# A change to a kernel

A Trainium2 kernel in raw Bass. Each change is traced through the code before it is run; then its result is given, and at the end why.

## The inputs

From the reference program:

~~~python
kernel_name = 'mk_adaln_d4_jaxref_r8_5e1dcc'
~~~

The reference program's inputs, by name, type and shape:

~~~text
L0_attn_hidden_states: float32 [4, 512, 256]
L0_attn_conv_w: float32 [8192, 1, 4]
L0_attn_w_qkv: float32 [256, 8192]
L0_attn_w_z: float32 [256, 4096]
L0_attn_w_b: float32 [256, 32]
L0_attn_w_a: float32 [256, 32]
L0_attn_w_out: float32 [4096, 256]
L0_attn_dt_bias: float32 [32]
L0_attn_A_log: float32 [32]
L0_attn_norm_w: float32 [128]
L0_ffn_gate_w: float32 [16, 256]
L0_ffn_w1: bfloat16 [16, 176, 256]
L0_ffn_w2: bfloat16 [16, 256, 176]
L0_ffn_w3: bfloat16 [16, 176, 256]
L0_ffn_sw1: bfloat16 [352, 256]
L0_ffn_sw2: bfloat16 [256, 352]
L0_ffn_sw3: bfloat16 [352, 256]
L0_c: float32 [4, 256]
L0_wmod: float32 [256, 1536]
L1_attn_wq: float32 [256, 3072]
L1_attn_wkv_a: float32 [256, 128]
L1_attn_kv_norm_w: float32 [64]
L1_attn_wkv_b: float32 [64, 4096]
L1_attn_wo: float32 [2048, 256]
L1_ffn_wq_gate: int32 [704, 256]
L1_ffn_s_gate: float32 [704]
L1_ffn_wq_up: int32 [704, 256]
L1_ffn_s_up: float32 [704]
L1_ffn_wq_down: int32 [256, 704]
L1_ffn_s_down: float32 [256]
L1_c: float32 [4, 256]
L1_wmod: float32 [256, 1536]
L2_attn_Wq_w: float32 [256, 256]
L2_attn_Wq_b: float32 [256]
L2_attn_Wo_w: float32 [256, 256]
L2_attn_Wo_b: float32 [256]
L2_attn_rms_w: float32 [256]
L2_ffn_select_weight: float32 [8, 256, 8]
L2_ffn_select_mean_diff: float32 [8, 256]
L2_ffn_imp_center: float32 [8]
L2_ffn_imp_slope: float32 [8]
L2_ffn_lora_update: float32 [8, 256, 8]
L2_ffn_lora_degen: float32 [8, 256, 8]
L2_ffn_bias_w: float32 [8, 256]
L2_ffn_debias_w: float32 [8, 256]
L2_c: float32 [4, 256]
L2_wmod: float32 [256, 1536]
L3_attn_Wq: float32 [256, 256]
L3_attn_Wk: float32 [256, 256]
L3_attn_Wv: float32 [256, 256]
L3_attn_Wo: float32 [256, 256]
L3_ffn_W1: float32 [1024, 256]
L3_ffn_W2: float32 [256, 1024]
L3_ffn_W3: float32 [1024, 256]
L3_c: float32 [4, 256]
L3_wmod: float32 [256, 1536]
~~~

## The kernel

This version passes the check below. Parts that the changes do not touch are left out, as marked.

~~~python
from contextlib import ExitStack
import numpy as np
import concourse.bass as bass
from concourse import mybir
ALU = mybir.AluOpType
ACT = mybir.ActivationFunctionType
AX_X = mybir.AxisListType.X
F32 = mybir.dt.float32
BF16 = mybir.dt.bfloat16
I32 = mybir.dt.int32
P = 128
NB, S, D = 4, 512, 256
# ... lines 13 to 15 left out
HALF = P // 2
# ... lines 17 to 37 left out
class Phase:
# ... lines 39 to 49 left out
    def clear(self):
        ids = sorted(s.num for s in self.sems)
        start = ids[0]
        for a, b in zip(ids, ids[1:] + [None]):
# ... lines 54 to 104 left out
def modulations(k, later):
    nc, d = k.nc, k.dram
    with Phase(nc, "mod") as ph:
# ... lines 108 to 121 left out
        with nc.Block() as block:
# ... lines 123 to 136 left out
            def _(act):
# ... lines 138 to 140 left out
                def broadcast(l):
                    for kk in range(KD):
                        for b in range(NB):
                            last = act.activation(cbc[:, l, kk, b, :], k.ones[:, :], ACT.Copy,
# ... lines 145 to 147 left out
                for l in range(LAYERS):
                    if l + 1 < LAYERS:
                        broadcast(l + 1)
                    for n in range(4):
                        act.wait_ge(gates, 4 * l + n + 1)
                        after(act, gates_kept, 4 * (l - 1) + n + 1)
                        act.activation(raw[:, n, :], k.bank[1 + n][:, :], ACT.Copy, scale=4.0).then_inc(raw_s, 1)
# ... lines 155 to 391 left out
HEADS = range(RPH)
# ... lines 393 to 402 left out
def delta_pipeline(k, ph, gates, rates):
# ... lines 404 to 426 left out
    kkm = sb("kkm", [P, NB, P])
# ... lines 428 to 431 left out
    inj, et, vs, ttb = per("inj"), per("et"), per("vs"), per("ttb")
# ... lines 433 to 435 left out
    c0, c_odd, c_even, off = small("c0"), small("c_odd"), small("c_even"), small("off")
    turn = [sb(f"turned{j}", [P, 4, NB, HALF]) for j in HEADS]
# ... lines 438 to 440 left out
    names = """ar_in t_flip t_vt t_ks t_z t_qs t_pu t_ku t_yt a_ct a_c a_inv a_t11 a_xs a_u12 a_vs a_zs a_ms a_yt
        v_et v_u v_t v_w v_t0 v_x0 v_u2 v_qs v_o v_y v_s v_y2 p_in p_nt p_pt p_sd""".split()
    hs = [{n: sem(f"{n}{j}") for n in names} for j in HEADS]
# ... lines 444 to 446 left out
    halves = (slice(0, HALF), slice(HALF, P))
    LO, HI = halves
    TS, CT, EYE = (3, 0, 2, 0, 2, 0), 1, 3
    MOVED = (slice(1, 4, 2), slice(0, 2), slice(1, 3), slice(0, 2))
    T_AT = (1, 0, 1, 0, 0)
    def power(i, j):
        return c0[j] if i == 0 else c_odd[j] if i % 2 else c_even[j]
    def target(j, p):
        return halves[p if j == 0 else 1 - p]
# ... lines 456 to 476 left out
    def pow_bank(j):
        return bank[S_BANK[j]][:, 0:NB * HALF].rearrange("p (b n) -> p b n", b=NB)
    def turn_bank(j):
        return bank[Q_BANK[j]][:, :].rearrange("p (b a n) -> p b a n", b=NB, a=2)
# ... lines 481 to 507 left out
        if m == 0:
            pe.wait_ge(s["v_cv"], count(q, V_ITEMS))
        elif m == 4:
            pe.wait_ge(s["a_sq"], turned(q, NC))
        else:
            pe.wait_ge(s["a_z"], 2 * NC * q + m)
        for i in range(2):
            for kk in range(KD):
                last = pe.matmul(bank[PJ_B][:, i * D:(i + 1) * D],
                                 k.hT[:, kk, 2 * (m % 2) + i, m // 2 * P:(m // 2 + 1) * P],
                                 wvz[:, kk, RPH * DH:], start=(kk == 0), stop=(kk == KD - 1))
        last.then_inc(s["t_zp"], 1)
    def turn_kq(pe, q, n):
        if n == 0:
            after(pe, s["a_z"], 2 * NC * q + 4)
            pe.wait_ge(s["a_si"], count(q, V_ITEMS + K_ITEMS))
        if n == NC:
            after(pe, s["a_z"], 2 * NC * q + 8)
            pe.wait_ge(s["a_si"], count(q, ITEMS))
        after(pe, s["a_sq"], turned(q, n) if n % NC or q < 0 else 0)
        f = key if n < NC else query
        each_turned(pe, PJ_B, lambda b: f((q + 1) % 2, n % NC, b)).then_inc(s["t_kq"], 1)
    def rec_free(pe, t, j):
        if t >= 0 and t % NC:
            pe.wait_ge(hs[j]["v_s"], open_chunks(t))
        elif t >= 0:
            pe.wait_ge(hs[j]["v_o"], carried(t))
    def kk_prod(pe, t):
        rec_free(pe, t, 0)
        par, c = next_par(t), next_chunk(t)
        each(pe, R_BANK[0], lambda b: key(par, c, b), lambda b: key(par, c, b)).then_inc(s["t_kk"], 1)
    def qk_prod(pe, t):
        rec_free(pe, t, 1)
        par, c = next_par(t), next_chunk(t)
        each(pe, R_BANK[1], lambda b: key(par, c, b), lambda b: query(par, c, b)).then_inc(s["t_qk"], 1)
    def flip(pe, t):
        for j in HEADS:
            after(pe, hs[j]["v_u"], t)
            after(pe, hs[j]["a_u12"], t)
            for b in range(NB):
                for p in halves:
                    last = pe.matmul(pow_bank(j)[p, b, :], c0[j][p, b, :], turn[j][p, EYE, b, :], start=True, stop=True)
            last.then_inc(hs[j]["t_flip"], 1)
    def next_power(pe, t, i):
        for j in HEADS:
            pe.wait_ge(hs[j]["a_ct"], 5 * t + i + 1)
            after(pe, hs[j]["a_c"], 4 * t + i if i else 0)
        for b in range(NB):
            for p in range(2):
                for j in HEADS:
                    last = pe.matmul(pow_bank(j)[target(j, p), b, :], turn[j][halves[p], CT, b, :], power(i, j)[halves[p], b, :],
                                     start=True, stop=True)
        last.then_inc(s["t_c"], 1)
    def next_turned(pe, t, i):
        for j in HEADS:
            if i:
                pe.wait_ge(hs[j]["v_t"], 5 * t + i)
            else:
                after(pe, hs[j]["a_xs"], t)
        for b in range(NB):
            for p in range(2):
                for j in HEADS:
                    if i < 4:
                        out, moved = turn_bank(j)[target(j, p), b, :, :], turn[j][halves[p], MOVED[i], b, :]
                    else:
                        out, moved = turn_bank(j)[target(j, p), b, T_AT[i], :], turn[j][halves[p], TS[i], b, :]
                    last = pe.matmul(out, power(i, j)[halves[p], b, :], moved, start=True, stop=True)
        last.then_inc(s["t_q"], 1)
    def inverse(pe, t):
        for j in HEADS:
# ... lines 578 to 586 stand in the diff
                for j in HEADS:
                    last = pe.matmul(pow_bank(j)[target(j, p), b, :], turn[j][halves[p], TS[5], b, :], c_odd[j][halves[p], b, :],
                                     start=True, stop=True)
        last.then_inc(s["t_inv"], 1)
    def corner_left(pe, t):
# ... lines 592 to 606 stand in the diff
        if c == 0:
            pe.wait_ge(s["a_si"], count(t // NC, V_ITEMS))
        after(pe, s["v_acc"], t)
        each_turned(pe, R_BANK[j], lambda b: vr[:, j, b, c * P:(c + 1) * P]).then_inc(hs[j]["t_vt"], 1)
    def ks(pe, t, j):
        par, c = rec_par(t), rec_chunk(t)
        pe.wait_ge(hs[j]["a_vs"], t + 1)
        after(pe, hs[j]["v_s"], open_chunks(t - 1))
        each(pe, R_BANK[j], lambda b: key(par, c, b), lambda b: St[j][:, b, :]).then_inc(hs[j]["t_ks"], 1)
    def z_prod(pe, t, j):
        h, c = hs[j], rec_chunk(t)
        if c:
            pe.wait_ge(h["v_x0"], carried(t))
        else:
            pe.wait_ge(h["a_vs"], t + 1)
        after(pe, h["a_u12"], t)
        src = x0[j] if c else vs[j]
        each(pe, R_BANK[j], lambda b: ttb[j][:, b, :], lambda b: src[:, b, :]).then_inc(h["t_z"], 1)
    def qs(pe, t, j):
        par, c = rec_par(t), rec_chunk(t)
        pe.wait_ge(hs[j]["a_zs"], t + 1)
        each(pe, R_BANK[j], lambda b: query(par, c, b), lambda b: St[j][:, b, :]).then_inc(hs[j]["t_qs"], 1)
    def pu(pe, t, j):
        h = hs[j]
        pe.wait_ge(h["a_zs"], t + 1)
        if rec_chunk(t):
            pe.wait_ge(h["v_qs"], carried(t))
        after(pe, h["p_pt"], t)
        each(pe, R_BANK[j], lambda b: pto[j][:, b, :], lambda b: zz[j][:, b, :]).then_inc(h["t_pu"], 1)
    def ku(pe, t, j):
        h, par, c = hs[j], rec_par(t), rec_chunk(t)
        pe.wait_ge(h["v_u2"], open_chunks(t))
        if c:
            pe.wait_ge(h["v_o"], carried(t))
        else:
            pe.wait_ge(h["v_y"], t + 1)
        each(pe, R_BANK[j], lambda b: kt[:, par, c, b, :], lambda b: x0[j][:, b, :]).then_inc(h["t_ku"], 1)
    def y_turn(pe, t, j, more=True):
        h = hs[j]
        pe.wait_ge(h["v_y2"], t + 1)
        if more:
            pe.wait_ge(s["a_qk"] if j else s["v_kk"], t + 1)
        each_turned(pe, R_BANK[j], lambda b: yy[j][:, b, :]).then_inc(h["t_yt"], 1)
    def w_out(pe, t, j):
        c = rec_chunk(t)
        for i in HEADS: pe.wait_ge(hs[i]["a_yt"], t + 1)
        if c == 0:
            pe.wait_ge(s["p_wb"], t // NC + 1)
        for b in range(NB):
            last = pe.matmul(bank[R_BANK[b // 2]][:, (b % 2) * D:(b % 2 + 1) * D], ww[j][:, b, :],
                             wob[:, j, b, :], start=(j == 0 and b % 2 == 0), stop=(j == RPH - 1 and b % 2 == 1),
                             skip_group_check=True)
        if j == RPH - 1:
            last.then_inc(s["t_wo"], 1)
    def tensor_stage(pe, t):
        q, a = t // NC, t % NC
        old = rec_chunk(t) > 0
        flip(pe, t)
        if a == 0: project(pe, q, 0)
        if a == 1: project_z(pe, q, 0)
        if a == 2: project(pe, q, 12)
        if a == 3: project_z(pe, q, 6)
        for j in HEADS: v_turn(pe, t, j)
        next_power(pe, t, 0)
        next_turned(pe, t, 0)
        if old:
            for j in HEADS: ks(pe, t, j)
        if a == 0: project(pe, q, 1)
        if a == 1: project(pe, q, 8)
        if a == 2: project(pe, q, 13)
# ... lines 677 to 702 left out
        if a == 3: turn_kq(pe, q, 6)
        next_power(pe, t, 4)
        next_turned(pe, t, 4)
        if a:
            for j in HEADS: ku(pe, t, j)
        if a == 0:
            project(pe, q, 5)
            project(pe, q, 6)
        if a == 1: project_z(pe, q, 3)
        if a == 2:
            turn_kq(pe, q, 2)
            turn_kq(pe, q, 3)
        if a == 3: turn_kq(pe, q, 7)
        inverse(pe, t)
        kk_prod(pe, t)
        qk_prod(pe, t)
        if a == 1: project(pe, q, 11)
        if a == 2: project_z(pe, q, 4)
        corner_left(pe, t)
        for j in HEADS: y_turn(pe, t, j)
        if a == 0: project(pe, q, 7)
        if a == 2: project_z(pe, q, 5)
        corner(pe, t)
        for j in HEADS: w_out(pe, t, j)
    def tap(act, q, n):
        N = count(q, n)
        act.wait_ge(s["t_pj"], N + 1)
        if n % NB == 0 and n < V_ITEMS:
            act.wait_ge(hs[n // NB]["t_vt"], NC * q + 1)
        if n == V_ITEMS and q >= 0:
            for j in HEADS: act.wait_ge(hs[j]["t_ks"], carried(NC * q))
        if n == V_ITEMS + K_ITEMS and q >= 0:
            for j in HEADS: act.wait_ge(hs[j]["t_qs"], carried(NC * q))
        act.activation(raw(q, n), pj_bank(n), ACT.Copy, scale=taps(n)[:, TAPS - 1:TAPS]).then_inc(s["a_pj"], 1)
    def silu(act, q, n):
        N = count(q, n)
        act.wait_ge(s["v_cv"], N + 1)
        act.activation(raw(q, n), raw(q, n), ACT.Silu).then_inc(s["a_si"], 1)
    def silu_z(act, q, m):
        act.wait_ge(s["t_zp"], 2 * NC * q + m + 1)
        for j in HEADS: after(act, hs[j]["v_y"], NC * q + m // 2)
        out = zs[:, m // 2 % 2, 2 * (m % 2):2 * (m % 2) + 2, :, :].rearrange("p b j n -> p (b j n)")
        act.activation(out, bank[PJ_B][:, :], ACT.Silu).then_inc(s["a_z"], 1)
    def squares(act, q, n):
        par, N = (q + 1) % 2, turned(q, n)
        act.wait_ge(s["t_kq"], N + 1)
        if n < NC - 1:
            act.activation(kt[:, par, n, :, :], b4(PJ_B), ACT.Copy)
        if q >= 0:
            act.wait_ge(s["t_wo"], NC * q + (2 if n < NC else 3))
        after(act, s["v_ss"], N - 1)
        act.activation(ww[n % 2][:, :, :], b4(PJ_B), ACT.Square).then_inc(s["a_sq"], 1)
    def v_scaled(act, t, j):
        h, par, c = hs[j], rec_par(t), rec_chunk(t)
        act.wait_ge(h["t_vt"], t + 1)
        if c == 0:
            after(act, s["p_vec"], t // NC)
        after(act, h["t_z"], t)
        after(act, h["v_x0"], carried(t - 1))
        for b in range(NB):
            last = act.activation(vs[j][:, b, :], bank[R_BANK[j]][:, b * P:(b + 1) * P], ACT.Copy,
                                  scale=vsc[:, par, c, b:b + 1])
        last.then_inc(h["a_vs"], 1)
    def turned_start(act, t, j):
        act.wait_ge(hs[j]["t_flip"], t + 1)
        act.activation(turn[j][:, CT, :, :], pow_bank(j), ACT.Copy).then_inc(hs[j]["a_ct"], 1)
    def keep_power(act, t, i, j):
        act.wait_ge(s["t_c"], 5 * t + i + 1)
        act.activation(power(i + 1, j)[:, :, :], pow_bank(j), ACT.Copy).then_inc(hs[j]["a_c"], 1)
    def keep_turned(act, t, i, j):
        act.wait_ge(s["t_q"], 5 * t + i + 1)
# ... lines 774 to 792 stand in the diff
        act.activation(qkm[:, :, :], b4(R_BANK[1]), ACT.Copy).then_inc(s["a_qk"], 1)
    def z_copy(act, t, j):
        h = hs[j]
        act.wait_ge(h["t_z"], t + 1)
        after(act, h["t_pu"], t)
        after(act, h["v_u2"], open_chunks(t - 1))
        act.activation(zz[j][:, :, :], b4(R_BANK[j]), ACT.Copy).then_inc(h["a_zs"], 1)
    def mean_sq(act, t, j):
        h = hs[j]
        act.wait_ge(h["v_y"], t + 1)
        after(act, s["p_rho"], t)
        for b in range(NB):
            last = act.activation(zz[j][:, b, :], yy[j][:, b, :], ACT.Square, accum_out=ms[:, j, b:b + 1])
        last.then_inc(h["a_ms"], 1)
    def y_copy(act, t, j):
        q, a = t // NC, t % NC
        act.wait_ge(hs[j]["t_yt"], t + 1)
        if a > 1:
            act.wait_ge(s["v_ss"], turned(q, NC if a == 2 else 2 * NC))
        act.activation(ww[j][:, :, :], b4(R_BANK[j]), ACT.Copy).then_inc(hs[j]["a_yt"], 1)
    def scalar_stage(act, t):
        q, a = t // NC, t % NC
        for j in HEADS: turned_start(act, t, j)
        for j in HEADS: v_scaled(act, t, j)
        if a == 0: tap(act, q, 0)
        if a == 1: silu_z(act, q, 0)
        if a == 2: tap(act, q, 12)
        if a == 3: silu_z(act, q, 6)
        for j in HEADS: keep_power(act, t, 0, j)
        for j in HEADS: keep_turned(act, t, 0, j)
        if a == 0: tap(act, q, 1)
        if a == 1: tap(act, q, 8)
        if a == 2: tap(act, q, 13)
        if a == 3: silu_z(act, q, 7)
        for j in HEADS: keep_power(act, t, 1, j)
        for j in HEADS: keep_turned(act, t, 1, j)
        for j in HEADS: z_copy(act, t, j)
        if a == 0:
            silu(act, q, 0)
            tap(act, q, 2)
        if a == 1: silu_z(act, q, 1)
        if a == 2:
            silu(act, q, 12)
            squares(act, q, 0)
        if a == 3: squares(act, q, 4)
        for j in HEADS: keep_power(act, t, 2, j)
        for j in HEADS: keep_turned(act, t, 2, j)
        if a == 0:
            silu(act, q, 1)
            tap(act, q, 3)
        if a == 1:
            silu(act, q, 8)
            tap(act, q, 9)
        if a == 2:
            silu(act, q, 13)
            tap(act, q, 14)
        if a == 3: squares(act, q, 5)
        for j in HEADS: keep_power(act, t, 3, j)
        for j in HEADS: keep_turned(act, t, 3, j)
        if a == 0:
            silu(act, q, 2)
            tap(act, q, 4)
        if a == 1:
            silu(act, q, 9)
            silu_z(act, q, 2)
            tap(act, q, 10)
        if a == 2:
            silu(act, q, 14)
            squares(act, q, 1)
            tap(act, q, 15)
# ... lines 863 to 931 left out
    def kk_mask(dve, t):
        dve.wait_ge(s["t_kk"], order(t) + 1)
        for j in HEADS: after(dve, hs[j]["p_nt"], t + 1)
        dve.tensor_tensor(kkm[:, :, :], b4(R_BANK[0]), mask_bc(k.neglt[:, :], NB), ALU.mult).then_inc(s["v_kk"], 1)
    def decay(dve, t, j):
# ... lines 937 to 939 left out
        after(dve, h["p_nt"], t + 1)
        after(dve, h["p_pt"], t + 1)
        dve.tensor_tensor_scan(et[j][:, :, :].rearrange("p b n -> p (b n)"), ar[j][:, :],
                               inj[j][:, :, :].rearrange("p b n -> p (b n)"), 0.0, ALU.mult, ALU.add)\
            .then_inc(h["v_et"], 1)
    def start_power(dve, t, j):
# ... lines 946 to 949 left out
        for half in halves:
            last = dve.tensor_tensor(c0[j][half, :, :], kkm[half, :, half], et[j][half, :, half], ALU.mult)
        last.then_inc(h["v_u"], 1)
    def grow(dve, t, i, j):
# ... lines 954 to 957 left out
        old, new, add = turn[j][:, TS[i], :, :], turn[j][:, TS[i + 1], :, :], turn_bank(j)[:, :, T_AT[i], :]
        if i == 0 or j == 0:
            last = dve.tensor_tensor(new, old, add, ALU.add)
        else:
            for p in range(2):
                last = dve.tensor_tensor(new[halves[1 - p]], old[halves[p]], add[halves[1 - p]], ALU.add)
        last.then_inc(h["v_t"], 1)
    def last_factor(dve, t, j):
        dve.wait_ge(s["t_c"], 5 * t + 5)
        dve.tensor_tensor(c_odd[j][:, :, :], pow_bank(j), turn[j][:, EYE, :, :], ALU.add).then_inc(hs[j]["v_w"], 1)
# ... lines 968 to 1017 left out
        for i in range(2):
            x = k.x[:, 2 * i:2 * i + 2, c, :]
            last = dve.tensor_tensor(x, x, bank[R_BANK[i]][:, :].rearrange("p (b n) -> p b n", b=2), ALU.add)
        last.then_inc(s["v_acc"], 1)
    def vector_stage(dve, t):
        q, a = t // NC, t % NC
        old = rec_chunk(t) > 0
        if a == 0: convolve(dve, q, 0)
        if a == 1: scaled_out(dve, q)
        if a == 2: convolve(dve, q, 12)
        for j in HEADS: grow(dve, t, 0, j)
        if old:
            for j in HEADS: rhs(dve, t, j)
        if a == 0: convolve(dve, q, 1)
        if a == 1: convolve(dve, q, 8)
        if a == 2: convolve(dve, q, 13)
        for j in HEADS: grow(dve, t, 1, j)
        if a == 0: convolve(dve, q, 2)
        if a:
            for j in HEADS: update(dve, t, j)
        for j in HEADS: grow(dve, t, 2, j)
        if a == 2: norms(dve, q, 0)
        if a == 3: norms(dve, q, 4)
        if old:
            for j in HEADS: q_state(dve, t, j)
        if a == 0: convolve(dve, q, 3)
        if a == 1: convolve(dve, q, 9)
        if a == 2: convolve(dve, q, 14)
        if a == 3: norms(dve, q, 5)
        for j in HEADS: grow(dve, t, 3, j)
        for j in HEADS: output(dve, t, j)
        if a == 2: norms(dve, q, 1)
        if a == 3: norms(dve, q, 6)
        for j in HEADS: last_factor(dve, t, j)
        for j in HEADS: grow(dve, t, 4, j)
        if a == 0: convolve(dve, q, 4)
        if a == 1: convolve(dve, q, 10)
        if a == 2: convolve(dve, q, 15)
        if a:
            for j in HEADS: state(dve, t, j)
        for j in HEADS: normed(dve, t, j)
        if a == 2:
            norms(dve, q, 2)
            norms(dve, q, 3)
            key_vectors(dve, q)
        if a == 3:
            norms(dve, q, 7)
            query_vectors(dve, q)
        if a == 0: convolve(dve, q, 5)
        for j in HEADS: decay(dve, t, j)
        kk_mask(dve, t)
        for j in HEADS: start_power(dve, t, j)
        if a == 0:
            convolve(dve, q, 6)
            convolve(dve, q, 7)
        if a == 1: convolve(dve, q, 11)
        collect(dve, t)
    def next_gates(pool, q, kh):
        par = (q + 1) % 2
        pool.tensor_copy(cg[:, par, :, :, :, :].rearrange("p j i c b -> p (j i c b)"),
                         gates[:, bass.ds(RPH * kh, RPH), :, :, :].rearrange("p j i c b -> p (j i c b)"))\
            .then_inc(s["p_cg"], 1)
    def injected(pool, t, j):
        after(pool, hs[j]["v_et"], t)
        if next_chunk(t) == 0:
            pool.wait_ge(s["v_vec"], 7 * (max(t // NC, 0) + 1))
        pool.tensor_tensor(inj[j][:, :, :], mask_bc(k.ident[:, :], NB), row_bc(R[:, next_par(t), j, next_chunk(t), :], P),
                           ALU.mult).then_inc(hs[j]["p_in"], 1)
    def off_diagonal(pool, t, j):
        h = hs[j]
# ... lines 1088 to 1094 stand in the diff
        after(pool, h["v_et"], t)
        pool.wait_ge(h["t_pu"], t + 1)
        pool.tensor_tensor(pto[j][:, :, :], qkm[:, :, :], et[j][:, :, :], ALU.mult).then_inc(h["p_pt"], 1)
    def faded(pool, t, j):
        h, par, c = hs[j], rec_par(t), rec_chunk(t)
        after(pool, h["v_s"], open_chunks(t - 1))
        pool.wait_ge(h["t_qs"], carried(t))
        pool.tensor_tensor(St[j][:, :, :], St[j][:, :, :], row_bc(cg[:, par, j, 4, c, :], P), ALU.mult)\
            .then_inc(h["p_sd"], 1)
    def rms(pool, t):
        par, c = rec_par(t), rec_chunk(t)
        for j in HEADS: pool.wait_ge(hs[j]["a_ms"], t + 1)
        if c == 0:
            after(pool, s["v_q"], 2 * (t // NC))
            after(pool, s["p_fh"], t // NC)
        for j in HEADS: after(pool, hs[j]["v_y2"], t)
        pool.tensor_tensor(rho[:, 0, :, :], ms[:, :, :], mask_bc(f2[:, par, c, :], RPH), ALU.mult).then_inc(s["p_r"], 1)
        pool.wait_ge(s["p_r"], 3 * t + 1)
        pool.tensor_scalar(rho[:, 0, :, :], rho[:, 0, :, :], 1.0e-6, None, ALU.add).then_inc(s["p_r"], 1)
        pool.wait_ge(s["p_r"], 3 * t + 2)
        pool.tensor_tensor(rho[:, 1, :, :].rearrange("p j b -> p (j b)"), rho[:, 0, :, :].rearrange("p j b -> p (j b)"),
                           k.nhalf[:, 0:RPH * NB], ALU.pow).then_inc(s["p_r"], 1)
        pool.wait_ge(s["p_r"], 3 * t + 3)
        pool.tensor_tensor(rho[:, 2, :, :], rho[:, 1, :, :], mask_bc(fh[:, par, c, :], RPH), ALU.mult).then_inc(s["p_rho"], 1)
    fl = lambda v: v.rearrange("p c b -> p (c b)")
    def value_scale(pool, q):
        par, n = (q + 1) % 2, max(q, 0)
        pool.wait_ge(s["v_sse"], 2 * n + 1)
        pool.tensor_tensor(fl(vsc[:, par, :, :]), fl(sse[:, par, 0, :, :]), k.phalf[:, :], ALU.pow).then_inc(s["p_vec"], 1)
    def query_scale(pool, q):
        par, n = (q + 1) % 2, max(q, 0)
        pool.wait_ge(s["v_sse"], 2 * n + 2)
        pool.tensor_tensor(fl(fh[:, par, :, :]), fl(sse[:, par, 1, :, :]), k.nhalf[:, 0:NB * NC], ALU.pow)\
            .then_inc(s["p_fs"], 1)
        pool.wait_ge(s["p_fs"], n + 1)
        pool.tensor_scalar(fl(fh[:, par, :, :]), fl(fh[:, par, :, :]), DH ** -0.5, None, ALU.mult)\
            .then_inc(s["p_fh"], 1)
    def gated_out(pool, q):
        pool.wait_ge(s["v_wo"], q + 1)
        pool.wait_ge(s["t_wo"], NC * q + 1)
        for j in HEADS:
            last = pool.tensor_tensor(wob[:, j, :, :], mask_bc(wo[:, j, :], NB), k.gate[:, 0, :, :], ALU.mult)
        last.then_inc(s["p_wb"], 1)
    def pool_stage(pool, t, kh):
        q, a = t // NC, t % NC
        inner = 0 < rec_chunk(t) < NC - 1
        if a == 1: gated_out(pool, q)
        if a == 2: next_gates(pool, q, kh + q + 1)
# ... lines 1143 to 1148 stand in the diff
        rms(pool, t)
        if a == 3: query_scale(pool, q)
    zeroed = (*ttb, *pto, *x0, *zz, *ww, *yy, *vs, *St, *et, zs, wob, vsc, fh, f2, nG, cg, rec, vr)
    with nc.Block() as block:
        @block.sync
        def _(sp):
            sp.dma_start(wkq[:, :, :], d["L0_wkq"][0]).then_inc(s["kq_in"], 16)
            sp.dma_start(ckq[:, :, :], d["L0_ckq"][0]).then_inc(s["kq_in"], 16)
            sp.dma_start(wvz[:, :, :], d["L0_wvz"][0]).then_inc(s["vz_in"], 16)
            sp.dma_start(cv[:, :, :], d["L0_cv"][0]).then_inc(s["vz_in"], 16)
            sp.dma_start(nw[:, :], d["L0_attn_norm_w"].unsqueeze(1)).then_inc(s["vz_in"], 16)
            for j in HEADS:
                sp.dma_start(turn[j][:, EYE, :, :], d["idstack"]).then_inc(s["vz_in"], 16)
            for j in HEADS:
                sp.dma_start(ar[j][:, :], rates[0, j, 0].partition_broadcast(P)).then_inc(hs[j]["ar_in"], 16)
            sp.wait_ge(s["t_pj"], K_ITEMS + Q_ITEMS)
            sp.wait_ge(s["v_cv"], K_ITEMS + Q_ITEMS)
            sp.dma_start(wkq[:, :, :], d["L0_wkq"][1]).then_inc(s["kq_in"], 16)
            sp.dma_start(ckq[:, :, :], d["L0_ckq"][1]).then_inc(s["kq_in"], 16)
            sp.wait_ge(s["vz_in"], 16 * 5)
            sp.wait_ge(s["kq_in"], 16 * 4)
            for j in HEADS: sp.wait_ge(hs[j]["ar_in"], 16)
        @block.tensor
        def _(pe):
            pe.wait_ge(s["kq_in"], 32)
            for n in range(V_ITEMS, ITEMS):
                project(pe, -1, n)
            for n in range(2 * NC):
                turn_kq(pe, -1, n)
            kk_prod(pe, -1)
            qk_prod(pe, -1)
        @block.scalar
        def _(act):
            act.wait_ge(s["kq_in"], 32)
            for n in range(V_ITEMS, ITEMS):
                tap(act, -1, n)
                silu(act, -1, n)
            act.wait_ge(s["init_s"], len(zeroed))
            for n in range(2 * NC):
                squares(act, -1, n)
            qk_copy(act, -1)
        @block.vector
        def _(dve):
            for n in range(V_ITEMS, ITEMS):
                convolve(dve, -1, n)
            for n in range(2 * NC):
                norms(dve, -1, n)
            dve.wait_ge(s["init_s"], len(zeroed))
            key_vectors(dve, -1)
            query_vectors(dve, -1)
            for j in HEADS: decay(dve, -1, j)
            kk_mask(dve, -1)
            for j in HEADS: start_power(dve, -1, j)
        @block.gpsimd
        def _(pool):
            for v in zeroed:
                pool.memset(v[tuple([slice(None)] * len(v.shape))], 0.0).then_inc(s["init_s"], 1)
            pool.memset(kq[:, 1, :, :, S - P:], 0.0)
            pool.memset(gates[:, KH * RPH:, :, :, :], 0.0)
            pool.wait_ge(s["init_s"], len(zeroed))
            next_gates(pool, -1, 0)
            for j in HEADS: injected(pool, -1, j)
            value_scale(pool, -1)
            query_scale(pool, -1)
    ph.clear()
    with nc.Fori(0, KH - ROUND + 1, ROUND) as kh:
        with nc.Block() as block:
            @block.sync
            def _(sp):
                for t in range(STAGES):
# ... lines 1219 to 1345 left out
def expert_mlp(k, tag, tiles, up, shares, w2):
    nc = k.nc
    LAG = 2
    with Phase(nc, tag) as ph:
# ... lines 1350 to 1361 left out
        with nc.Block() as block:
# ... lines 1363 to 1385 left out
            def _(act):
                def high(n):
                    act.wait_ge(hid_s, n + 1)
                    after(act, down_s, n - LAG)
                    act.activation(slot(n)[:, 0, :], hid[:, n % 2, :], ACT.Copy).then_inc(high_s, 1)
                def middle(n):
                    act.wait_ge(rest_s, n + 1)
                    act.activation(slot(n)[:, 1, :], rest[:, n % 2, :], ACT.Copy).then_inc(mid_s, 1)
# ... lines 1394 to 1432 left out
def experts(k):
# ... lines 1434 to 1436 left out
    with Phase(nc, "moe") as ph:
# ... lines 1438 to 1440 left out
        hs = ph.sb("h_split", [P, 3, KD, NB, S], BF16)
        shT = ph.sb("sharesT", [P, NB, S], BF16)
        with Phase(nc, "route") as p2:
# ... lines 1444 to 1467 left out
            with nc.Block() as block:
# ... lines 1469 to 1486 left out
                def _(act):
# ... lines 1488 to 1490 left out
                    act.activation(idb[:, :], k.ident[:, :], ACT.Copy).then_inc(cst, 1)
                    for i in range(2):
                        act.activation(part(0, i), hv(i), ACT.Copy).then_inc(hi_s, 1)
                    for i in range(2):
                        act.wait_ge(r_s, i + 1)
                        act.activation(part(1, i), rest[:, 0, :, :], ACT.Copy).then_inc(mid_s, 1)
                    for i in range(2):
                        act.wait_ge(turned, i + 1)
                        act.activation(shT[:, 2 * i:2 * i + 2, :].rearrange("p b n -> p (b n)"), bankb(i), ACT.Copy)\
# ... lines 1500 to 1588 left out
def hadamard_mlp(k):
    nc, d = k.nc, k.dram
    with Phase(nc, "hmlp") as ph:
        w = ph.sb("w", [P, KD, 2, HID3])
        dw = ph.sb("dw", [P, NH3, D])
        with Phase(nc, "fwht") as p2:
# ... lines 1595 to 1602 left out
            with nc.Block() as block:
# ... lines 1604 to 1628 left out
                def _(act):
                    for i in range(NH3 // 2):
                        act.wait_ge(turned, i + 1)
                        act.activation(dw[:, 2 * i:2 * i + 2, :].rearrange("p m n -> p (m n)"), k.bank[i][:, :], ACT.Copy,
# ... lines 1633 to 1635 left out
def attend(k, tag, heads, group, qT, kT, values, oT, blocks=None):
    nc = k.nc
    with Phase(nc, tag) as ph:
# ... lines 1639 to 1660 left out
        with nc.Block() as block:
            @block.tensor
            def _(pe):
# ... lines 1664 to 1671 left out
                def turn(h, t):
# ... lines 1673 to 1678 left out
                def weigh_pair(h):
# ... lines 1680 to 1683 left out
                    for j in range(NC):
                        for i in (h, h + 1):
                            head = order[i]
                            at = head % group * own // wide * wide
                            heads_here = wide // own
                            last = pe.matmul(bank[6 + g % 2][at:at + wide, j * P:S], values(head, j, at, wide), pt[:, i % 4, j, j * P:S],
# ... lines 1690 to 1694 left out
                for h in range(heads + 3):
                    for t in range(NC + lead):
# ... lines 1697 to 1700 left out
                        if t >= lead and 1 <= h <= heads:
                            turn(h - 1, t - lead)
# ... lines 1703 to 1767 left out
            def _(act):
# ... lines 1769 to 1778 left out
                def keep(h, t):
# ... lines 1780 to 1782 left out
                    act.activation(pt[:, h % 4, 0:t + 1, t * P:(t + 1) * P],
                                   bank[4 + t % 2][:, 0:keys(t)].rearrange("p (j n) -> p j n", n=P), ACT.Copy).then_inc(kept, 1)
                for h in range(heads + 3):
# ... lines 1786 to 1790 left out
                    if h >= 3 and (h - 1) % group == 0:
                        g = (h - 1) // group - 1
                        act.wait_ge(summed, group // 2 * (g + 1))
                        act.activation(oT[:, g, :], bank[6 + g % 2][:, :], ACT.Copy).then_inc(out, 1)
# ... lines 1795 to 1823 left out
def latent_attention(k):
    nc, d = k.nc, k.dram
    HG = 2
    with Phase(nc, "mla") as ph:
# ... lines 1828 to 1834 left out
        with Phase(nc, "absorb") as p2:
# ... lines 1836 to 1846 left out
            with nc.Block() as block:
# ... lines 1848 to 1864 left out
                def _(act):
                    for i in range(4):
                        act.wait_ge(q_s, i + 1)
                        for kk in range(KD):
                            last = act.activation(wA[:, kk, 4 * i:4 * i + 4, 0:RANK],
                                                  k.bank[i][:, kk * 4 * RANK:(kk + 1) * 4 * RANK].rearrange("p (h n) -> p h n", h=4),
                                                  ACT.Copy)
                        last.then_inc(kept, 1)
                    for i in range(4):
                        act.wait_ge(v_s, i + 1)
                        act.activation(wvo[:, 2 * i:2 * i + 2, :].rearrange("p g n -> p (g n)"), k.bank[4 + i][:, :], ACT.Copy)\
# ... lines 1876 to 1895 left out
        with nc.Fori(0, NB) as b:
            with Phase(nc, "mla_prep") as p2:
                names = "ht kv raw sq sse rs nrm nw rot rots lat kt ktt vps qa qx qn qs qc qd".split()
                s = {n: p2.sem(n) for n in names}
                with nc.Block() as block:
# ... lines 1901 to 1927 left out
                    def _(act):
                        act.wait_ge(s["kv"], 1)
                        act.activation(raw[:, :, :].rearrange("p t n -> p (t n)"), k.bank[0][:, :], ACT.Copy).then_inc(s["raw"], 1)
# ... lines 1931 to 1935 left out
                        for h in range(H1):
                            act.wait_ge(s["qa"], h + 1)
                            act.activation(q[0:RANK, h, :], k.bank[2 + h % 4][0:RANK, :], ACT.Copy, scale=SC).then_inc(s["qn"], 1)
                        act.wait_ge(s["kt"], 1)
                        act.activation(kT[:, :], k.bank[1][:, :], ACT.Copy).then_inc(s["ktt"], 1)
                        act.wait_ge(s["lat"], 1)
                        for i in range(2):
                            act.activation(vp[:, i, :, i * RANK:(i + 1) * RANK], kv[:, :, 0:RANK], ACT.Copy).then_inc(s["vps"], 1)
# ... lines 1944 to 1985 left out
def head_values(act, vp, src, done):
    n = P // DK2
    for t in range(NC):
        for g in range(KD):
            dst = vp[:, t, g * n * P:g * n * P + n * (P + DK2)].rearrange("p (h n) -> p h n", h=n)[:, :, 0:DK2]
            last = act.activation(dst, src(t, g).rearrange("p (h n) -> p h n", h=n), ACT.Copy)
# ... lines 1992 to 1998 left out
def rotary_prep(k, w, keys, values):
    nc, d = k.nc, k.dram
    G = P // DK2
    with Phase(nc, "rot_prep") as ph:
# ... lines 2003 to 2016 left out
        with nc.Block() as block:
# ... lines 2018 to 2062 left out
            def _(act):
                for s in range(NB + 1):
                    if s < NB:
                        for i in range(2):
# ... lines 2067 to 2069 left out
                            act.activation(htok[:, s % 2, 2 * i:2 * i + 2, :].rearrange("p t d -> p (t d)"), bank[i][:, :],
                                           ACT.Copy).then_inc(tok, 1)
# ... lines 2072 to 2076 left out
                    if s > 0:
                        b = s - 1
                        for kk in range(KD):
                            act.wait_ge(xt, KD * b + kk + 1)
                            after(act, qp, 2 * KD * (b - 1))
                            act.activation(xnT[:, b % 2, kk, :], bank[2 + kk][:, :], ACT.Copy, scale=w["rms"][:, kk:kk + 1])\
# ... lines 2083 to 2089 left out
                        for i in range(2):
                            act.wait_ge(vt, 2 * b + i + 1)
                            act.activation(values[:, b, 2 * i:2 * i + 2, :, 0:DK2].rearrange("p t h n -> p (t h) n"),
                                           bank[2 + i][:, :].rearrange("p (h n) -> p h n", n=DK2), ACT.Copy).then_inc(vts, 1)
# ... lines 2094 to 2129 left out
def rotary_attend(k, w, keys, values):
    nc = k.nc
    with Phase(nc, "rot_att") as ph:
# ... lines 2133 to 2147 left out
        for G in range(NG + 4):
            if 1 <= G <= NG:
                users.append(("turn", G - 1))
# ... lines 2151 to 2159 left out
        def ring_free(pe, u):
# ... lines 2161 to 2164 left out
            if before[0] == "turn":
# ... lines 2166 to 2172 left out
        with nc.Block() as block:
            @block.tensor
            def _(pe):
                def scores(G, st):
                    for i in range(HPG):
                        after(pe, maxed, nth(G, st, i) - HPG)
                        at = 0
                        rows = keys[32 * i:32 * (i + 1), G, :]
                        for t in SCORE_TILES[st]:
                            pe.matmul(bank[i][:, at:at + (t + 1) * P], rows[:, t * P:(t + 1) * P], rows[:, 0:(t + 1) * P],
                                      start=(at == 0), stop=False, skip_group_check=True)
                            at += (t + 1) * P
                    for i in range(HPG):
                        at = 0
                        for t in SCORE_TILES[st]:
                            at += (t + 1) * P
                            last = pe.matmul(bank[i][:, at - P:at], k.ident_h[:, :], k.causal_h[:, :], start=False,
                                             stop=(t == SCORE_TILES[st][-1]), skip_group_check=True)
                        last.then_inc(scored, 1)
                def turn_max(G):
                    pe.wait_ge(maxed, nth(G, 2, HPG - 1))
                    ring_free(pe, ("turn", G))
                    for t in range(NC):
                        last = pe.transpose(ring(("turn", G))[:, t * P:(t + 1) * P], mx[:, G % 2, t, :], k.ident[:, :])
                    last.then_inc(turned, 1)
                def turned_scores(G, first):
                    pe.wait_ge(shifted, G + 1)
                    for n in range(first, first + RING):
# ... lines 2201 to 2203 left out
                        at = 0
                        r = slice(32 * i, 32 * (i + 1))
                        for j in TURNED_TILES[st]:
                            last = pe.matmul(ring(u)[:, at:at + (NC - j) * P], keys[r, G, j * P:(j + 1) * P],
                                             own[r, G % 2, j * P:S], start=(at == 0), stop=(j == TURNED_TILES[st][-1]),
                                             skip_group_check=True)
                            at += (NC - j) * P
# ... lines 2211 to 2268 left out
            def _(dve):
                def maximum(G, st):
                    for i in range(HPG):
                        dve.wait_ge(scored, nth(G, st, i))
                        after(dve, turned, G - 1)
                        at, col = 0, 32 * i + DK2
                        for t in SCORE_TILES[st]:
                            last = dve.tensor_reduce(mx[:, G % 2, t, col:col + 1], bank[i][:, at:at + (t + 1) * P], AX_X,
                                                     ALU.max, negate=True)
                            at += (t + 1) * P
                        last.then_inc(maxed, 1)
                def shift(G):
                    dve.wait_ge(turned, G + 1)
                    after(dve, scoredT, 3 * HPG * (G - 1))
                    dve.scalar_tensor_tensor(own[:, G % 2, :], keys[:, G, :], w["rows"][:, 0:1], ring(("turn", G))[:, :],
# ... lines 2284 to 2315 left out
            def _(act):
                def exponent(G, n):
# ... lines 2318 to 2320 left out
                    at, width = (0, 512, 1024)[st], (512, 512, 256)[st]
                    act.activation(e[:, G % 2 * HPG + i, at:at + width], ring(("exp", G, st, i))[:, 0:width], ACT.Exp,
                                   scale=DK2 ** -0.5).then_inc(expd, 1)
                def take(G):
                    act.wait_ge(weighed, G + 1)
                    after(act, back, G - 1)
                    act.activation(raw[:, G % 2, :], bank[7][:, :], ACT.Copy).then_inc(taken, 1)
                def keep_out(b):
                    after(act, projected, 2 * b)
                    for kk in range(KD):
                        act.wait_ge(turned_out, KD * b + kk + 1)
                        act.activation(oT[:, kk, :], ring(("kept", b, kk))[:, :], ACT.Copy).then_inc(kept, 1)
# ... lines 2333 to 2378 left out
def block_prepare(k, w, keys, queries, values):
    nc = k.nc
    with Phase(nc, "blk_prep") as ph:
        projected, evicted, vproj, vkept = (ph.sem(n) for n in ("projected", "evicted", "vproj", "vkept"))
        bank = k.bank
        with nc.Block() as block:
# ... lines 2385 to 2415 left out
            def _(act):
                for b in range(NB):
                    for i in range(2):
                        act.wait_ge(vproj, 2 * b + i + 1)
                        act.activation(values[:, b, 2 * i:2 * i + 2, :, :].rearrange("p t h n -> p (t h n)"), bank[i][:, :],
                                       ACT.Copy).then_inc(vkept, 1)
        ph.clear()
def block_attend(k, w, keys, queries, values):
# ... lines 2424 to 2426 left out
    with Phase(nc, "blk_att") as ph:
# ... lines 2428 to 2440 left out
        doing = {n: (lambda G, lag=lag: 0 <= G - lag < NG) for n, lag in
                 (("score", 0), ("turn", 1), ("first", 1), ("sum", 2), ("second", LAG), ("weigh", LAG + 1))}
        batch_out = lambda G: (G - LAG - 5) // HPG if G >= LAG + 5 and (G - LAG - 5) % HPG == 0 else None
        slots, users = {}, []
        for G in rounds:
            if doing["turn"](G):
                users.append(("turn", G - 1))
# ... lines 2448 to 2459 left out
        def ring_free(pe, u):
# ... lines 2461 to 2464 left out
            if before[0] == "turn":
# ... lines 2466 to 2472 left out
        with nc.Block() as block:
            @block.tensor
            def _(pe):
                def scores(G, st):
                    for i in range(HPG):
                        after(pe, maxed, nth(G, HPG * st + i) - HPG)
                        at = 0
                        r = slice(32 * i, 32 * (i + 1))
                        for t in SCORE_TILES[st]:
                            pe.matmul(bank[i][:, at:at + (t + 1) * P], queries[r, G, t * P:(t + 1) * P],
                                      keys[r, G, 0:(t + 1) * P], start=(at == 0), stop=False, skip_group_check=True)
                            at += (t + 1) * P
                    for i in range(HPG):
                        at = 0
                        for t in SCORE_TILES[st]:
                            at += (t + 1) * P
                            last = pe.matmul(bank[i][:, at - P:at], k.ident_h[:, :], k.blockneg_h[:, :], start=False,
                                             stop=(t == SCORE_TILES[st][-1]), skip_group_check=True)
                        last.then_inc(scored, 1)
                def turn_max(G):
                    pe.wait_ge(maxed, nth(G, 3 * HPG - 1))
                    ring_free(pe, ("turn", G))
                    for t in range(NC):
                        last = pe.transpose(ring(("turn", G))[:, t * P:(t + 1) * P], mx[:, G % 2, t, :], k.ident[:, :])
                    last.then_inc(turned, 1)
                def turned_scores(which, done, G, first):
                    for n in range(first, first + RING):
# ... lines 2500 to 2502 left out
                        at = 0
                        r = slice(32 * i, 32 * (i + 1))
                        for j in TURNED_TILES[st]:
                            last = pe.matmul(ring(u)[:, at:at + (NC - j) * P], keys[r, G, j * P:(j + 1) * P],
                                             queries[r, G, j * P:S], start=(at == 0), stop=(j == TURNED_TILES[st][-1]),
                                             skip_group_check=True)
                            at += (NC - j) * P
# ... lines 2510 to 2547 left out
                for G in rounds:
                    first, second = doing["first"](G), doing["second"](G)
                    if doing["turn"](G): turn_max(G - 1)
# ... lines 2551 to 2565 left out
            def _(dve):
                def maximum(G, st):
                    for i in range(HPG):
                        dve.wait_ge(scored, nth(G, HPG * st + i))
                        after(dve, turned, G - 1)
                        at, col = 0, 32 * i + DK2
                        for t in SCORE_TILES[st]:
                            blocks = (t + 1) * P // BLOCK
                            last = dve.tensor_reduce(mx[:, G % 2, t, col:col + blocks],
                                                     inner(bank[i][:, at:at + (t + 1) * P]), AX_X, ALU.max, negate=True)
                            at += (t + 1) * P
                        last.then_inc(maxed, 1)
                def shift(G):
                    dve.wait_ge(scored, 3 * HPG * (G + 1))
                    dve.tensor_tensor(queries[:, G, :], queries[:, G, :], w["seen"][:, :], ALU.add).then_inc(hidden, 1)
                    dve.wait_ge(hidden, G + 1)
                    dve.wait_ge(turned, G + 1)
                    dve.tensor_tensor(queries[:, G, :], queries[:, G, :], ring(("turn", G))[:, :], ALU.add).then_inc(shifted, 1)
# ... lines 2584 to 2605 left out
                for G in rounds:
                    if doing["turn"](G): shift(G - 1)
# ... lines 2608 to 2614 left out
            def _(act):
                def exponent(which, G, n):
                    first = which == "first"
                    st, i = divmod(n, HPG)
                    at, width = (0, 512, 1024)[st], (512, 512, 256)[st]
                    act.wait_ge(scored1 if first else scored2, nth(G, n))
                    after(act, summed if first else weighed, G)
                    act.activation((e if first else wt)[:, i, at:at + width], ring((which, G, n))[:, 0:width], ACT.Exp)\
                        .then_inc(expd1 if first else expd2, 1)
                def take(G):
                    act.wait_ge(summed, G + 1)
                    after(act, shared, G - HPG + 1)
                    act.activation(sums[:, G % HPG, :], bank[7][:, :], ACT.Copy).then_inc(taken, 1)
# ... lines 2628 to 2639 left out
            def _(pool):
                def clear_corners(t, done, upto, G, at, n):
                    for i in range(HPG):
                        pool.wait_ge(upto, nth(G, HPG * n + i))
                        ev = t[:, i, at:at + (1024 if n == 1 else 2 * P)].rearrange("p (a n) -> p a n", a=2)[:, :, 0:P]
# ... lines 2645 to 2676 left out
def low_rank_update(k):
    nc, d = k.nc, k.dram
    N, R = LN_N, LN_N * LN_S
    with Phase(nc, "lora") as ph:
# ... lines 2681 to 2723 left out
        with nc.Fori(0, NB) as b:
            with Phase(nc, "lora_run") as p2:
                s = {n: p2.sem(n) for n in names}
                pr_bank = k.bank[2][:, :].rearrange("p (t n) -> p t n", t=NC)
                with nc.Block() as block:
# ... lines 2729 to 2753 left out
                    def _(act):
                        for i in range(2):
                            act.wait_ge(s["tk"], i + 1)
                            act.activation(htok[:, 2 * i:2 * i + 2, :].rearrange("p t d -> p (t d)"), k.bank[i][:, :], ACT.Copy)\
# ... lines 2758 to 2769 left out
                        act.activation(bT[:, :, :].rearrange("p t n -> p (t n)"), k.bank[3][:, :], ACT.Copy).then_inc(s["btc"], 1)
# ... lines 2771 to 2967 left out
~~~

## The check

Each version is built for the chip and then run in the instruction-level simulator with its race detector on. The run must end, and the outputs must be finite and agree with the reference within bounds. A version can fail by a data race, a semaphore race, a deadlock, NaN or inf, wrong values, a read of memory that it has not written, or a refusal by the build. The simulator fills memory that was never written with NaN and refuses most reads of bytes that still belong to an earlier tile. The race detector takes semaphore waits and drains, with what follows from them, as order. Queue order serves between TensorE's matmuls and transposes, except in the row-tile case below; on another engine it does not order a compute instruction's write after an earlier compute instruction's read, whatever the distance. It also counts as data races, when nothing orders them, two engines on one PSUM bank and 32-partition quadrant, reads included; two matmuls from different row tiles of one tiling mode into one bank and quadrant; and two Pool instructions in which different Q7 cores both read or both write the same 16 partitions, the cores being counted from each operand's start partition. A wait on an engine's compute instruction covers its earlier compute instructions. Most reads of SBUF or PSUM bytes last written under another tensor's name are refused, padding included.

## Change 1, to the kernel above

~~~diff
--- before.py
+++ after.py
@@ -578,9 +578,8 @@
             pe.wait_ge(hs[j]["v_w"], t + 1)
             pe.wait_ge(hs[j]["v_t"], 5 * t + 5)
         for b in range(NB):
-            for j in HEADS:
-                at = halves[j]
-                last = pe.matmul(turn_bank(j)[LO, b, 0, :], c_odd[j][at, b, :], turn[j][at, TS[5], b, :], start=True, stop=True)
+            for at, j in zip(halves, HEADS):
+                last = pe.matmul(turn_bank(j)[at, b, 0, :], c_odd[j][at, b, :], turn[j][at, TS[5], b, :], start=True, stop=True)
         last.then_inc(s["t_t11"], 1)
         for b in range(NB):
             for p in range(2):
@@ -592,15 +591,19 @@
         for j in HEADS:
             pe.wait_ge(hs[j]["a_t11"], t + 1)
             pe.wait_ge(hs[j]["p_nt"], t + 1)
-            for b in range(NB):
-                last = pe.matmul(turn_bank(j)[HI, b, 0, :], off[j][LO, b, :], c_even[j][LO, b, :], start=True, stop=True)
+        for b in range(NB):
+            for j in HEADS:
+                last = pe.matmul(turn_bank(j)[halves[1 - j], b, 0, :], off[j][halves[j], b, :], c_even[j][halves[j], b, :],
+                                 start=True, stop=True)
         last.then_inc(s["t_xs"], 1)
     def corner(pe, t):
         for j in HEADS:
             pe.wait_ge(hs[j]["a_xs"], t + 1)
             pe.wait_ge(hs[j]["a_inv"], t + 1)
-            for b in range(NB):
-                last = pe.matmul(pow_bank(j)[LO, b, :], off[j][HI, b, :], ttb[j][HI, b, HI], start=True, stop=True)
+        for b in range(NB):
+            for j in HEADS:
+                moved = c_even[j][LO, b, :] if j else ttb[j][HI, b, HI]
+                last = pe.matmul(pow_bank(j)[halves[j], b, :], off[j][halves[1 - j], b, :], moved, start=True, stop=True)
         last.then_inc(s["t_u12"], 1)
     def v_turn(pe, t, j):
         c = rec_chunk(t)
@@ -774,19 +777,21 @@
         act.activation(turn[j][:, CT, :, :], turn_bank(j)[:, :, 1 - T_AT[i], :], ACT.Copy).then_inc(hs[j]["a_ct"], 1)
     def first_block(act, t, j):
         act.wait_ge(s["t_t11"], t + 1)
-        act.activation(c_even[j][LO, :, :], turn_bank(j)[LO, :, 0, :], ACT.Copy).then_inc(hs[j]["a_t11"], 1)
+        act.activation(c_even[j][halves[j], :, :], turn_bank(j)[halves[j], :, 0, :], ACT.Copy).then_inc(hs[j]["a_t11"], 1)
     def diagonal(act, t, j):
         act.wait_ge(s["t_inv"], t + 1)
         act.wait_ge(hs[j]["t_z"], t + 1)
         for half in halves:
             last = act.activation(ttb[j][half, :, half], pow_bank(j)[half, :, :], ACT.Copy)
+        if j:
+            last = act.activation(c_even[j][LO, :, :], pow_bank(j)[HI, :, :], ACT.Copy)
         last.then_inc(hs[j]["a_inv"], 1)
     def left_copy(act, t, j):
         act.wait_ge(s["t_xs"], t + 1)
-        act.activation(off[j][HI, :, :], turn_bank(j)[HI, :, 0, :], ACT.Copy).then_inc(hs[j]["a_xs"], 1)
+        act.activation(off[j][halves[1 - j], :, :], turn_bank(j)[halves[1 - j], :, 0, :], ACT.Copy).then_inc(hs[j]["a_xs"], 1)
     def corner_copy(act, t, j):
         act.wait_ge(s["t_u12"], t + 1)
-        act.activation(ttb[j][LO, :, HI], pow_bank(j)[LO, :, :], ACT.Copy).then_inc(hs[j]["a_u12"], 1)
+        act.activation(ttb[j][LO, :, HI], pow_bank(j)[halves[j], :, :], ACT.Copy).then_inc(hs[j]["a_u12"], 1)
     def qk_copy(act, t):
         act.wait_ge(s["t_qk"], order(t) + 1)
         for j in HEADS: after(act, hs[j]["p_pt"], t + 1)
@@ -1088,7 +1093,9 @@
         after(pool, h["v_et"], t)
         after(pool, s["v_kk"], t)
         after(pool, s["t_xs"], t)
-        pool.tensor_tensor(off[j][LO, :, :], kkm[LO, :, HI], et[j][LO, :, HI], ALU.mult).then_inc(h["p_nt"], 1)
+        if j:
+            pool.wait_ge(hs[0]["p_nt"], t + 1)
+        pool.tensor_tensor(off[j][halves[j], :, :], kkm[LO, :, HI], et[j][LO, :, HI], ALU.mult).then_inc(h["p_nt"], 1)
     def scores(pool, t, j):
         h = hs[j]
         after(pool, s["a_qk"], t)
@@ -1143,6 +1150,7 @@
         for j in HEADS: injected(pool, t, j)
         if a == 3: value_scale(pool, q)
         for j in HEADS: off_diagonal(pool, t, j)
+        pool.wait_ge(hs[1]["p_nt"], t + 1)
         if inner:
             for j in HEADS: faded(pool, t, j)
         for j in HEADS: scores(pool, t, j)
~~~

### Trace

1. Hunks in order.
- `inverse`: the T11 matmul of head 1 writes `turn_bank(1)[HI]` instead of `[LO]`; head 0 is unchanged.
- `corner_left`: both heads' waits come first, matmuls interleave by `b`; head 1 reads `off[1][HI]`, `c_even[1][HI]`, writes `turn_bank(1)[LO]`.
- `corner`: same reorder; head 1 reads `off[1][LO]` and `c_even[1][LO]`, writes `pow_bank(1)[HI]`.
- `first_block`: head 1 copies HI to `c_even[1][HI]`.
- `diagonal`: head 1 adds a copy `pow_bank(1)[HI]` to `c_even[1][LO]`, which now carries `a_inv`.
- `left_copy`: head 1 writes `off[1][LO]` from `turn_bank(1)[LO]`.
- `corner_copy`: head 1 reads `pow_bank(1)[HI]` into `ttb[1][LO, :, HI]`.
- `off_diagonal`: head 1 writes `off[1][HI]` from LO inputs, after `hs[0]["p_nt"] >= t+1`.
- `pool_stage`: added wait `hs[1]["p_nt"] >= t+1`.

2. Values and legality. `halves` has two entries and `RPH` is used as 2 (`hs[1]`, `halves[j]`). Head 1 chain: A = `kkm[LO,:,HI]*et[1][LO,:,HI]` now at partitions 64-127; T11 at 64-127; `corner_left` gives A.T @ T11 into partitions 0-63; `left_copy` puts X in `off[1][LO]`; `corner` gives X.T @ T22, with T22 = `pow_bank(1)[HI]`, the same data that `diagonal` puts in `ttb[1][HI,:,HI]`. The result goes from PSUM 64-127 to `ttb[1][LO,:,HI]`. Each matmul has both operands on one start partition (0 or 64) and 64 rows, which fits the tile position rule of the Trainium skill, "TensorE: Matmul & The Clock Gate". Shapes stay [64, 4, 64]. The two partition-moving ScalarE copies take partitions from dim 0 of each operand; the Trainium skill does not say more on a ScalarE shift of 64. The Pool instruction reads SBUF only. The arithmetic equals the old one.

3. Row tiles in one bank. `corner_left`: head 0 is row tile LO into `Q_BANK[0]`, quadrants 2-3; head 1 is row tile HI into `Q_BANK[1]`, quadrants 0-1. Did an earlier matmul of another row tile write the same bank and quadrant unordered? T11 of head 1 (row HI, partitions HI) follows `next_turned(4)`, whose writes into `turn_bank(1)[HI]` come from p=0, row LO. `inverse` waits `v_t >= 5t+5`, the `grow(4)` that read that output, so this is ordered. `corner_left` waits `a_t11`, behind T11. `corner` head 1 (row LO into `pow_bank(1)[HI]`) waits `a_inv`, behind `t_inv`; the next `flip` waits `a_u12 >= t`. All closed by printed waits.

4. `c_even[1]`. Last written by `keep_power(3)` as `power(4)`, read by `next_power(4)` and `next_turned(4)`. `first_block` waits `t_t11` and `diagonal` waits `t_inv`, both later TensorE instructions, so those reads are covered. New write to LO: `corner_left` reads only HI for head 1, so no overlap. `corner` reads LO after `a_inv >= t+1`, which rides on the new copy. The next write, `keep_power(t+1, 1)`, waits `t_c >= 5(t+1)+2`, after `corner(t)` on TensorE. The added copy reads `pow_bank(1)[HI]` before `corner` overwrites it, ordered by the same `a_inv`.

5. ScalarE against VectorE in PSUM. `first_block` reads `turn_bank(1)[HI]` after `t_t11`, behind `v_t >= 5t+5`; `keep_turned(4)` is on ScalarE itself. T11 writes slot 0 of HI, while `keep_turned(t,4)` reads slot `1 - T_AT[4]` = 1 of all 128 partitions. Is that read ordered before the T11 write? The printed waits of `inverse` are `v_w` and `v_t`; the waits of `grow` (954-957) and the rest of `scalar_stage` are left out. The old head 1 writes the same bank on LO with the same waits, and the read covers both halves in one instruction, so whatever orders it for LO orders it for HI.

6. `off[1][HI]`, now written by Pool. Readers: `corner_left(t)` only, after `p_nt >= t+1`. Write at t=1 needs `corner_left(0)` done: `after(pool, s["t_xs"], t)` gives `t_xs >= 1`. At t=0 there is no earlier reader in the trip. `off[1][LO]`: written by `left_copy(t)` after `t_xs >= t+1`, later on TensorE than `corner(t-1)`, its reader. Closed.

7. Pool cores. The check counts cores from each operand's start partition. In `off_diagonal(t,1)` the output starts at partition 64, so cores 0-3 write partitions 64-127 of SBUF, 16 each; the inputs are read at 0-63 by cores 0-3, as in any instruction starting at 0. An ordinary 128-partition instruction writes partition 64-79 with core 4. So `off_diagonal(t,1)` conflicts with any unordered Pool instruction that writes partitions 64-127 from another start partition. The Trainium skill, "GPSIMD Engine Reference", warns that consecutive Pool instructions are no barrier between cores.

8. Neighbours before it, stage t: `gated_out` (a=1), `next_gates` (a=2), `injected` twice, `value_scale` (a=3), `off_diagonal(t,0)`, and `rms(t-1)`, `query_scale`. The wait `hs[0]["p_nt"] >= t+1` is on `off_diagonal(t,0)`, and a wait on an engine's compute instruction covers its earlier compute instructions. Counts: `p_nt` rises once per stage, none in the prologue; t=0 waits 1, t=5 waits 6, the last stage waits `STAGES`, matching `pe.wait_ge(hs[j]["p_nt"], t + 1)`. The first line of `off_diagonal` after `h = hs[j]` is the printed `v_et` wait. Everything earlier is covered.

9. Neighbours after it: `faded`, `scores`, `rms`, all writing 128 partitions. `pool.wait_ge(hs[1]["p_nt"], t + 1)` stands before all of them and covers later stages too. Code after the last stage (1219-1345) also follows that wait.

10. Deadlock? Both new waits name an instruction already issued on the same queue. The reorder in `corner_left` and `corner` moves head 1's waits ahead of head 0's matmuls; the single `then_inc` (`t_xs`, `t_u12`) was already on the last matmul after all those waits, so no consumer could have depended on head 0 finishing earlier. Increments per stage are unchanged, so no wait becomes ambiguous.

11. Inputs `kkm`, `et[1]` are read as before. `kk_mask` and `decay` wait `p_nt >= t+1` before overwriting; unchanged. At t=0, `after(pool, v_et, 0)` relies on the prologue block and the loop boundary, reads that the change does not alter. `off[j]` is `small(...)` with both halves used before, so no new space and no unwritten read: each half is written before its first read (steps 4, 6).

12. Weighing. No certain fault appears. The riskiest new access is the Pool write `off[1][HI]` from LO inputs; it is fenced by `pool.wait_ge(hs[0]["p_nt"], t + 1)` before and `pool.wait_ge(hs[1]["p_nt"], t + 1)` after. Residual risks, in order: a race in the left-out scalar ordering, a build refusal of the Pool operand with differing start partitions. The forecast is a pass.

Verdict before the run: it passes the check (chance of passing: 80 in 100).

### Result

The version passed the check. It also gave the right result on a Trainium2 chip.

## Why change 1 passed

A near version failed with a data race:

~~~text
RaceCondition: Serialization hazard (Pool instruction with Q7 core 4 writing SBUF partitions 64-79 then Pool instruction with Q7 core 0 writing SBUF partitions 64-79): the earlier instruction is Pool instruction #44 and engine Pool is only synchronized with Pool instructions through #42 when the current instruction issues; two Q7 cores both reading, or both writing, the same 16 SBUF partitions at the same time can corrupt data and hang the Pool engine (seen on trn2 hardware). Make the Pool engine wait for the earlier instruction's completion before it issues the current one.
Earlier instruction:
[cut]
~~~

From that version to this one:

~~~diff
--- before.py
+++ after.py
@@ -1094,4 +1094,6 @@
         after(pool, s["v_kk"], t)
         after(pool, s["t_xs"], t)
+        if j:
+            pool.wait_ge(hs[0]["p_nt"], t + 1)
         pool.tensor_tensor(off[j][halves[j], :, :], kkm[LO, :, HI], et[j][LO, :, HI], ALU.mult).then_inc(h["p_nt"], 1)
     def scores(pool, t, j):
@@ -1149,4 +1151,5 @@
         if a == 3: value_scale(pool, q)
         for j in HEADS: off_diagonal(pool, t, j)
+        pool.wait_ge(hs[1]["p_nt"], t + 1)
         if inner:
             for j in HEADS: faded(pool, t, j)
~~~

The weakest place is the Pool write in `off_diagonal` for head 1: `off[j][halves[j], :, :]` now starts at partition 64 while `kkm[LO, :, HI]` and `et[j][LO, :, HI]` start at 0. The deciding rule comes from the check and its message: cores are counted from each operand's start partition, and two Pool instructions whose different Q7 cores write the same 16 partitions need a wait. Here core 0 writes partitions 64-79; a 128-partition write gives them to core 4. The Trainium skill, "GPSIMD Engine Reference", agrees that consecutive Pool instructions are no barrier between cores.

The near version lacked both waits. Its message has core 4 first, then core 0: #44 is likely `injected` for head 1, or a neighbouring full-width write, and the current instruction is the head 1 `off_diagonal`, the only printed Pool write of this pipeline that starts at partition 64. On trn2 this has been seen to corrupt data and hang the engine, as the message says; the near version was not run on a chip. `pool.wait_ge(hs[0]["p_nt"], t + 1)` closes that, because a wait on head 0's `off_diagonal` covers all earlier Pool instructions. `pool.wait_ge(hs[1]["p_nt"], t + 1)` fences the later writes of `faded`, `scores` and `rms`; no run of a version without only that line is shown. In the earlier kernel the write went to `off[j][LO]`, so core 0 wrote partitions 0-15 as in every neighbour.

The trace in hindsight. Steps 7 to 9 decided it: they found the shifted cores and both fencing waits, the hazard the near version hit. One premise of step 5 is false, without harm to the verdict: it asks what orders the read of `keep_turned(t,4)`, but the counts leave no room for such a call. `next_power` waits for `a_ct` at `5 * t + i + 1`, so `a_ct` rises five times a stage, and `turned_start` with `keep_turned` for 0 to 3 makes up all five. The last such read, `keep_turned` for 3, is ordered before the T11 write by the printed `a_ct` wait of `next_power(pe, t, 4)`.

Step 5 rested on the left-out waits of `grow` and partly on what ordered the old code; step 11 rested on the left-out loop boundary; step 9 on unseen code after the last stage; the [64, 4, 64] shapes assumed the left-out `small`. The result settles the doubts of steps 2 and 12: the build accepted the Pool operands with different start partitions and the partition-moving ScalarE copies, no race appeared in the scalar ordering, and the chip gave the right result.

To carry over. When a change moves a Pool operand to another start partition, recount which Q7 core touches each group of 16 partitions, and check for a Pool wait on completion both before and after that instruction.
